# A change to a kernel

A Trainium2 kernel in raw Bass. Each change is traced through the code before it is run; then its result is given, and at the end why.

## The inputs

From the reference program:

~~~python
kernel_name = 'mk_perceiver_d1_seqx_r4_e09b77'
~~~

The reference program's inputs, by name, type and shape:

~~~text
x: float32 [16, 64, 512]
ctx_2048: float32 [16, 1601, 512]
L0_xattn_q_w: float32 [512, 512]
L0_xattn_q_b: float32 [512]
L0_xattn_k_w: float32 [512, 512]
L0_xattn_k_b: float32 [512]
L0_xattn_v_w: float32 [512, 512]
L0_xattn_v_b: float32 [512]
L0_xattn_k_img_w: float32 [512, 512]
L0_xattn_k_img_b: float32 [512]
L0_xattn_v_img_w: float32 [512, 512]
L0_xattn_v_img_b: float32 [512]
L0_xattn_o_w: float32 [512, 512]
L0_xattn_o_b: float32 [512]
L0_xattn_norm_q_w: float32 [512]
L0_xattn_norm_k_w: float32 [512]
L0_xattn_norm_k_img_w: float32 [512]
L0_attn_w_q: float32 [512, 512]
L0_attn_w_k: float32 [512, 512]
L0_attn_w_v: float32 [512, 512]
L0_attn_w_o: float32 [512, 512]
L0_ffn_SU_ug: float32 [512]
L0_ffn_SU_dp: float32 [2048]
L0_ffn_Wscale_ug: float32 [4096]
L0_ffn_Wscale_dp: float32 [512]
L0_ffn_W_up: float32 [2048, 512]
L0_ffn_W_gate: float32 [2048, 512]
L0_ffn_W_down: float32 [512, 2048]
~~~

## The kernel

This version passes the check below. Parts that the changes do not touch are left out, as marked.

~~~python
from contextlib import ExitStack
import concourse.bass as bass
from concourse import mybir
ALU = mybir.AluOpType
ACT = mybir.ActivationFunctionType
F32 = mybir.dt.float32
F32R = mybir.dt.float32r
BF16 = mybir.dt.bfloat16
AX_X = mybir.AxisListType.X
P = 128
D = 512
C = D // P
B = 16
L = 64
NT = B * L // P
T = B * L
HD = 32
NP = 8
# ... lines 19 to 21 left out
UNITS = TXT // TU + 1
TILES = 3
KEYS = TXT + IU
INTER = 2048
NF = INTER // P
RND = 12582912.0
SM_SCALE = float(HD) ** -0.5
class Count:
    def __init__(self, eng, sem):
        self.eng, self.sem, self.base, self.n = eng, sem, 0, 0
    def step(self, ins):
        ins.then_inc(self.sem, 1)
        self.n += 1
    def settle(self):
        self.eng.wait_ge(self.sem, self.base + self.n)
def wait_from(eng, sem, value):
    if isinstance(value, int) and value <= 0:
        return
    eng.wait_ge(sem, value)
def unit_shape(u):
    return (TU, TU // TILES, u * TU) if u < UNITS - 1 else (IU, IU // TILES, TXT)
def layernorm(dve, me, src, dst, stats, mv, rstd, src_done, var_done, rstd_done, dst_done=None):
# ... lines 44 to 59 left out
def build_queries(nc, io, keep):
    with ExitStack() as ctx:
        def sb(name, shape, dt=F32):
            return ctx.enter_context(nc.sbuf_tensor(name, shape, dt))
        def ps(name):
            return ctx.enter_context(nc.psum_tensor(name, [P, 512], F32))
        def sem(name):
            return ctx.enter_context(nc.semaphore(name))
        x = sb("a_x", [P, NT, D])
        raw = sb("a_raw", [P, 2, C * D])
# ... lines 70 to 72 left out
        ident = sb("a_ident", [P, P])
        stats = sb("a_stats", [P, NT, 6])
        mv = sb("a_mv", [P, NT, 2])
        rstd = sb("a_rstd", [P, NT, 2])
        mhalf = sb("a_mhalf", [P, NT])
        xnT = sb("a_xnT", [P, 2, C, P])
        q = sb("a_q", [P, NT, D])
        junk = sb("a_junk", [P, D])
# ... lines 81 to 88 stand in the diff
        raw_in = [sem("a_raw_in0"), sem("a_raw_in1")]
        hi_done, lo_done = sem("a_hi_done"), sem("a_lo_done")
        dve_self, pool_self = sem("a_dve_self"), sem("a_pool_self")
        var_done, rstd_done, xn_done = sem("a_var_done"), sem("a_rstd_done"), sem("a_xn_done")
# ... lines 93 to 99 stand in the diff
            @block.sync
            def _(sp):
                sp.dma_start(x[:], io["x"]).then_inc(x_in, 16)
                sp.dma_start(ident[:], io["ident"]).then_inc(small_in, 16)
# ... lines 104 to 112 left out
                for c in range(C):
                    for half in range(2):
                        for v in range(2):
                            sp.wait_ge(qh_done, n + 1)
# ... lines 117 to 126 stand in the diff
                me.step(pool.memset(mhalf[:], -0.5))
                me.settle()
                pool.wait_ge(var_done, 1)
                pool.tensor_tensor(rstd[:, :, 0], rstd[:, :, 1], mhalf[:], ALU.pow).then_inc(rstd_done, 1)
                for n in range(4):
                    pool.wait_ge(hi_done, n + 1)
                    pool.tensor_tensor(keep["w_lo"][:, n, :], raw[:, n % 2, :],
                                       keep["w_hi"][:, n, :].bitcast(F32), ALU.subtract).then_inc(lo_done, 1)
                pool.wait_ge(ssq_done, 1)
                pool.tensor_tensor(rq[:, :, 0], rq[:, :, 1], mhalf[:], ALU.pow).then_inc(rq_done, 1)
            @block.scalar
            def _(act):
# ... lines 139 to 149 left out
                for c in range(C):
                    for half in range(2):
                        for v in range(2):
# ... lines 153 to 162 stand in the diff
            def _(dve):
                me = Count(dve, dve_self)
                dve.wait_ge(x_in, 16)
                layernorm(dve, me, x, x, stats, mv, rstd, None, var_done, rstd_done, xn_done)
# ... lines 167 to 180 left out
                for t in range(NT):
                    dve.tensor_scalar(q[:, t, :], q[:, t, :], rq[:, t, 0:1], None, ALU.mult).then_inc(q_done, 1)
                dve.wait_ge(w_done, 1)
                n = 0
                for c in range(C):
# ... lines 186 to 193 stand in the diff
            def _(pe):
                pe.wait_ge(small_in, 48)
# ... lines 196 to 225 left out
def build_cross(nc, io, keep):
    w_hi = keep["w_hi"][:].rearrange("p w (c n) -> p w c n", c=C)
    w_lo = keep["w_lo"][:].rearrange("p w (c n) -> p w c n", c=C)
    with ExitStack() as ctx:
        def sb(name, shape, dt=F32):
            return ctx.enter_context(nc.sbuf_tensor(name, shape, dt))
        def ps(name):
            return ctx.enter_context(nc.psum_tensor(name, [P, 512], F32))
        def sem(name):
            return ctx.enter_context(nc.semaphore(name))
        raw = sb("b_raw", [P, C * TU])
        hi = [sb("b_hi0", [P, C * TU], F32R), sb("b_hi1", [P, C * TU], F32R)]
        lo = [sb("b_lo0", [P, C * TU], F32R), sb("b_lo1", [P, C * TU], F32R)]
# ... lines 239 to 251 left out
        ident = sb("b_ident", [P, P])
        ones = sb("b_ones", [P, P])
# ... lines 254 to 257 left out
        mhalf = sb("b_mhalf", [P, TILES])
# ... lines 259 to 268 left out
        o_ps = ps("b_o")
        const_in, ctx_in, q_in, o_out = sem("b_const_in"), sem("b_ctx_in"), sem("b_q_in"), sem("b_o_out")
        hi_done, lo_done, zeroed = sem("b_hi_done"), sem("b_lo_done"), sem("b_zeroed")
# ... lines 272 to 274 left out
        v_mm, v_done, s_mm, s_done = sem("b_v_mm"), sem("b_v_done"), sem("b_s_mm"), sem("b_s_done")
# ... lines 276 to 279 left out
        dve_self, pool_self = sem("b_dve_self"), sem("b_pool_self")
        TT = (UNITS - 1) * TILES
        GROUPS = [(p, t0, 4) for p in range(NP) for t0 in range(0, TT, 4)] + [(p, TT, TILES) for p in range(NP)]
        NG = len(GROUPS)
# ... lines 284 to 286 left out
        LATE = NP - C
        def copied(eng, b, n):
            if n in by_act:
                eng.wait_ge(pta_done, len(by_act) * b + by_act.index(n) + 1)
            else:
                eng.wait_ge(ptv_done, len(by_dve) * b + by_dve.index(n) + 1)
# ... lines 293 to 295 left out
        with nc.Block() as block:
# ... lines 297 to 314 left out
                def step(b, last=False):
                    for u in range(2, UNITS):
                        load(b, u)
                    if not last:
                        load(b + 1, 0)
                    load_q(b, 1)
                    if not last:
                        load(b + 1, 1)
                        load_q(b + 1, 0)
                    sp.wait_ge(oT_done, b + 1)
                    sp.nop(nofuse=True)
                    sp.dma_start(keep["o_spill"][:, :, bass.ds(b * L, L)],
                                 oT[:].rearrange("p (c n) -> p c n", c=C)).then_inc(o_out, 16)
# ... lines 328 to 337 left out
            def _(pool):
# ... lines 339 to 341 left out
                pool.memset(mhalf[:], -0.5).then_inc(zeroed, 1)
                pool.wait_ge(zeroed, 4)
# ... lines 344 to 353 stand in the diff
                def step(b, bb, last=False):
# ... lines 355 to 364 stand in the diff
                        for oc in (2, 3):
                            pool.wait_ge(pool_self, 3 * g + oc - 1)
                            pool.wait_ge(sq_done, C * g + oc + 1)
                            ins = pool.tensor_tensor(ssum[:, 0:n], ssum[:, 0:n], sq[:, oc % 2, 0:n], ALU.add)
# ... lines 369 to 374 stand in the diff
                    pool.wait_ge(ratio_done, b + 1)
                    pool.wait_ge(eimg_done, NP * (b + 1))
                    pool.tensor_tensor(S[:, :, TXT:TXT + IMG], S[:, :, TXT:TXT + IMG],
                                       ratio[:].unsqueeze(2).broadcast_to([P, NP, IMG]), ALU.mult).then_inc(pimg_done, 1)
# ... lines 379 to 388 left out
            def _(act):
                def keys(b, u, oc):
# ... lines 391 to 395 left out
                    nc.scalar.activation(kh[:, oc, 0:n], k_ps[oc % 2][:, 0:n], ACT.Identity,
                                         bias=bias).then_inc(kh_done, 1)
                    if oc >= 2:
                        act.wait_ge(pool_self, 3 * g + 1)
                    else:
# ... lines 401 to 406 stand in the diff
                                         accum_out=sums[:, v, p:p + 1]).then_inc(eimg_done if v else etxt_done, 1)
                def finish(b):
# ... lines 409 to 411 left out
                    for n in by_act:
                        p, t0, k = GROUPS[n]
                        m = tile_shape(t0)[0]
                        act.wait_ge(pt_mm, NG * b + n + 1)
                        act.wait_ge(pv_mm, NG * b + n - 1)
                        nc.scalar.copy(pt[n % 2][0:m, 0:k, :],
                                       pt_ps[n % 4][0:m, 0:k * P].rearrange("p (k n) -> p k n", k=k)).then_inc(pta_done, 1)
# ... lines 419 to 441 stand in the diff
            @block.vector
            def _(dve):
                def keys(b, u, oc):
# ... lines 445 to 543 left out
            def _(pe):
                def keys(b, u, slot):
# ... lines 546 to 551 left out
                    pe.wait_ge(lo_done, g + 1)
                    for oc in range(C):
                        if u:
                            scores(b, u - 1, oc)
# ... lines 556 to 563 stand in the diff
                            pe.matmul(out, w_hi[:, w, c, o], h[:, c, :], start=c == 0, stop=False)
# ... lines 565 to 567 left out
                def values(b, u, slot, t):
                    g = UNITS * b + u
                    n, m, _ = unit_shape(u)
                    h = hi[slot][:, 0:C * n].rearrange("p (c n) -> p c n", c=C)
                    l = lo[slot][:, 0:C * n].rearrange("p (c n) -> p c n", c=C)
# ... lines 573 to 580 stand in the diff
                        pe.matmul(out, h[:, c, k], w_hi[:, w, c, :], start=c == 0, stop=False)
                        pe.matmul(out, h[:, c, k], w_lo[:, w, c, :], start=False, stop=False)
                        last = pe.matmul(out, l[:, c, k], w_hi[:, w, c, :], start=False, stop=c == C - 1)
                    last.then_inc(v_mm, 1)
# ... lines 585 to 667 left out
def build_self(nc, io, keep):
    with ExitStack() as ctx:
        def sb(name, shape, dt=F32):
            return ctx.enter_context(nc.sbuf_tensor(name, shape, dt))
        def ps(name):
            return ctx.enter_context(nc.psum_tensor(name, [P, 512], F32))
        def sem(name):
            return ctx.enter_context(nc.semaphore(name))
        x = keep["x"]
        attnT = sb("c_attnT", [P, C, T])
        xn = sb("c_xn", [P, NT, D])
        qT = sb("c_qT", [P, C, T])
        kT = sb("c_kT", [P, C, T])
        V = sb("c_V", [P, NT, D])
        wo = sb("c_wo", [P, C, D])
# ... lines 683 to 689 stand in the diff
        wscale = sb("c_wscale", [P, 4])
        ident = sb("c_ident", [P, P])
        identb = sb("c_identb", [P, P], BF16)
        ones = sb("c_ones", [P, P])
        mask = sb("c_mask", [P, L])
        block4 = sb("c_block4", [P, 4])
        mhalf = sb("c_mhalf", [P, NT])
        stats = sb("c_stats", [P, NT, 6])
        mv = sb("c_mv", [P, NT, 2])
        rstd = sb("c_rstd", [P, NT, 2])
# ... lines 700 to 712 left out
        t_ps = [ps("c_t0"), ps("c_t1")]
# ... lines 714 to 722 stand in the diff
        xq_done, xqT_mm, xqT_done = sem("c_xq_done"), sem("c_xqT_mm"), sem("c_xqT_done")
        diag_done, row_mm, row_done = sem("c_diag_done"), sem("c_row_mm"), sem("c_row_done")
        qk_mm, qk_done, v_mm, v_done = sem("c_qk_mm"), sem("c_qk_done"), sem("c_v_mm"), sem("c_v_done")
        qd_done, s_mm, s_done = sem("c_qd_done"), sem("c_s_mm"), sem("c_s_done")
        shift_done, exp_done, p_done = sem("c_shift_done"), sem("c_exp_done"), sem("c_p_done")
# ... lines 728 to 739 stand in the diff
                if half == 0 and t >= 1:
                    act.wait_ge(pv_mm, t)
                src = t_ps[half][:, :].rearrange("p (h n) -> p h n", h=8)
                for bb in range(2):
                    rows = slice(bb * L, (bb + 1) * L)
                    nc.scalar.copy(ptb[rows, half * 8:half * 8 + 8, bb, :], src[rows]).then_inc(pt_done, 1)
            act.wait_ge(pv_mm, t + 1)
            nc.scalar.copy(xn[:, t, :], o_ps[t % 2][:, :]).then_inc(o_done, 1)
# ... lines 748 to 778 stand in the diff
                    if t >= 1:
                        pool.wait_ge(s_mm, 2 * t)
                    for bb in range(2):
                        at = t * P + bb * L
                        pool.tensor_tensor(qd[:, bb, :, :, :].rearrange("p c e (h n) -> p c (e h) n", h=2),
                                           qT[:, :, at:at + L].unsqueeze(2).broadcast_to([P, C, 4, L]),
                                           block4[:].unsqueeze(1).unsqueeze(3).broadcast_to([P, C, 4, L]),
                                           ALU.mult).then_inc(qd_done, 1)
            @block.scalar
            def _(act):
# ... lines 789 to 798 stand in the diff
                        nc.scalar.copy(xqT[:, :, t * P:(t + 1) * P],
                                       t_ps[t % 2][:, 0:256].bitcast(BF16).rearrange("p (c n) -> p c n", c=C)
# ... lines 801 to 814 left out
            def _(dve):
# ... lines 816 to 832 left out
                dve.wait_ge(const_in, N_CONST)
                me.step(dve.tensor_tensor(vbs[:], vb[:, 0, :], vb[:, 1, :], ALU.add))
                me.settle()
# ... lines 836 to 856 stand in the diff
                for t in range(NT):
# ... lines 858 to 887 left out
                def probs(t):
                    slot = t % 2
                    s = S[:, slot, :, :, :].rearrange("p a b n -> p (a b) n")
                    dve.wait_ge(exp_done, t + 1)
                    me.step(dve.tensor_reduce(ssum[:, slot, :], s, AX_X, ALU.add))
                    me.settle()
                    me.step(dve.reciprocal(ssum[:, slot, :], ssum[:, slot, :]))
                    me.settle()
                    dve.tensor_tensor(s, s, ssum[:, slot, :].unsqueeze(2).broadcast_to([P, 2 * NP, L]),
# ... lines 897 to 905 stand in the diff
                    dve.wait_ge(y_mm, t + 1)
                    dve.scalar_tensor_tensor(out=x[:, t, :], in0=m_ps[t % 2][:, :], scalar=dq[:, t:t + 1], in1=x[:, t, :],
                                             op0=ALU.mult, op1=ALU.add).then_inc(x2_done, 1)
            @block.tensor
            def _(pe):
# ... lines 911 to 924 stand in the diff
                        pe.wait_ge(xq_done, n0 + t + 1)
# ... lines 926 to 1002 left out
def build_down(nc, io, keep):
    with ExitStack() as ctx:
        def sb(name, shape, dt=F32):
            return ctx.enter_context(nc.sbuf_tensor(name, shape, dt))
        def sem(name):
            return ctx.enter_context(nc.semaphore(name))
# ... lines 1009 to 1021 stand in the diff
                eng.wait_ge(sum_done, stage)
                eng.wait_ge(diff_done, stage)
            src, dst = wd[stage % 2], wd[(stage + 1) % 2]
# ... lines 1025 to 1029 left out
            ins.then_inc(done, 1)
        with nc.Block() as block:
            @block.sync
# ... lines 1033 to 1080 stand in the diff
        def sb(name, shape, dt=F32):
            return ctx.enter_context(nc.sbuf_tensor(name, shape, dt))
        def sem(name):
            return ctx.enter_context(nc.semaphore(name))
        x = keep["x"]
        xn = sb("z_xn", [P, NT, D])
        z_hi = sb("z_hi", [P, C, T], F32R)
        z_lo = sb("z_lo", [P, C, T], F32R)
        ident = sb("z_ident", [P, P])
# ... lines 1090 to 1092 left out
        mhalf = sb("z_mhalf", [P, NT])
        stats = sb("z_stats", [P, NT, 6])
        mv = sb("z_mv", [P, NT, 2])
        rstd = sb("z_rstd", [P, NT, 2])
        t_ps = [ctx.enter_context(nc.psum_tensor(f"z_t{i}", [P, 512], F32)) for i in range(4)]
        m_ps = [ctx.enter_context(nc.psum_tensor(f"z_m{i}", [P, 512], F32)) for i in range(4)]
        const_in, hadr_done, dve_self, zeroed = sem("z_const_in"), sem("z_hadr_done"), sem("z_dve_self"), sem("z_zeroed")
        var_done, rstd_done, xn_done = sem("z_var_done"), sem("z_rstd_done"), sem("z_xn_done")
        zT_mm, zh_done, zl_done = sem("z_zT_mm"), sem("z_zh_done"), sem("z_zl_done")
        y_mm, yh_done, yl_done = sem("z_y_mm"), sem("z_yh_done"), sem("z_yl_done")
# ... lines 1103 to 1105 left out
            def _(sp):
                for name, t in (("ident", ident), ("had", had), ("su_ug_cols", su)):
                    sp.dma_start(t[:], io[name]).then_inc(const_in, 16)
            @block.gpsimd
            def _(pool):
                pool.memset(mhalf[:], -0.5).then_inc(zeroed, 1)
                pool.wait_ge(zeroed, 1)
                pool.wait_ge(var_done, 1)
                pool.tensor_tensor(rstd[:, :, 0], rstd[:, :, 1], mhalf[:], ALU.pow).then_inc(rstd_done, 1)
            @block.scalar
            def _(act):
                act.wait_ge(const_in, 48)
                nc.scalar.copy(hadr[:], had[:]).then_inc(hadr_done, 1)
                for n, (c, half) in enumerate(GROUPS):
                    act.wait_ge(zT_mm, n + 1)
                    nc.scalar.activation(z_hi[:, c, half * 512:(half + 1) * 512], t_ps[n % 4][:, :], ACT.Copy,
                                         scale=su[:, c:c + 1]).then_inc(zh_done, 1)
                for n, (c, half) in enumerate(GROUPS):
                    act.wait_ge(y_mm, n + 1)
                    nc.scalar.copy(keep["y_hi"][:, c, half * 512:(half + 1) * 512], m_ps[n % 4][:, :]).then_inc(yh_done, 1)
# ... lines 1126 to 1161 left out
def build_ffn(nc, io, keep, out):
    HALF = T // 2
    with ExitStack() as ctx:
        def sb(name, shape, dt=F32):
            return ctx.enter_context(nc.sbuf_tensor(name, shape, dt))
        def sem(name):
            return ctx.enter_context(nc.semaphore(name))
        x, y_hi, y_lo = keep["x"], keep["y_hi"], keep["y_lo"]
        wraw = [sb(f"f_wraw{i}", [P, 2 * C * P]) for i in range(2)]
        whi = [sb(f"f_whi{i}", [P, 2, C, P], F32R) for i in range(2)]
        wlo = [sb(f"f_wlo{i}", [P, 2, C, P], F32R) for i in range(2)]
        h = sb("f_h", [P, 2, HALF])
# ... lines 1174 to 1191 stand in the diff
            act.wait_ge(h_done, n + 1)
            if half:
                act.wait_ge(y_mm, 4)
            nc.scalar.copy(h_hi[:, f, :], h[:, n % 2, :]).then_inc(hhi_done, 1)
        with nc.Block() as block:
# ... lines 1197 to 1214 stand in the diff
                for n in range(2 * NF):
                    pool.wait_ge(w_in[n % 2], 16 * (n // 2 + 1))
                    if n >= 2:
                        pool.wait_ge(u_mm, n - 1)
                    pool.tensor_copy(whi[n % 2][:].rearrange("p a c n -> p (a c n)"), wraw[n % 2][:]).then_inc(whi_done, 1)
                    pool.wait_ge(whi_done, n + 1)
                    pool.tensor_tensor(wlo[n % 2][:].rearrange("p a c n -> p (a c n)"), wraw[n % 2][:],
                                       whi[n % 2][:].rearrange("p a c n -> p (a c n)").bitcast(F32),
                                       ALU.subtract).then_inc(wlo_done, 1)
            @block.scalar
            def _(act):
                act.wait_ge(scales_done, 1)
                for half in range(2):
                    for f in range(NF):
                        n = half * NF + f
                        act.wait_ge(g_mm, n + 1)
                        if n >= 2:
# ... lines 1232 to 1243 stand in the diff
                    n = half * NF + f
# ... lines 1245 to 1249 left out
                for half in range(2):
                    for f in range(NF):
# ... lines 1252 to 1254 left out
                        dve.scalar_tensor_tensor(out=h[:, n % 2, :], in0=u_ps[n % 2][:, :], scalar=scales[:, 0, f:f + 1],
# ... lines 1256 to 1266 stand in the diff
                for half in range(2):
                    cols = slice(half * HALF, (half + 1) * HALF)
                    for f in range(NF):
                        n = half * NF + f
                        pe.wait_ge(wlo_done, n + 1)
                        for which, bank, done, mm in ((1, g_ps, gate_done, g_mm), (0, u_ps, h_done, u_mm)):
                            if n >= 2:
                                pe.wait_ge(done, n - 1)
                            for c in range(C):
                                pe.matmul(bank[n % 2][:, :], whi[n % 2][:, which, c, :], y_hi[:, c, cols], start=c == 0, stop=False)
                                pe.matmul(bank[n % 2][:, :], whi[n % 2][:, which, c, :], y_lo[:, c, cols], start=False, stop=False)
                                last = pe.matmul(bank[n % 2][:, :], wlo[n % 2][:, which, c, :], y_hi[:, c, cols],
# ... lines 1279 to 1285 stand in the diff
                            pe.wait_ge(y_done, n - 1)
                        tok = slice(t * P, (t + 1) * P)
                        for f in range(NF):
                            pe.matmul(y_ps[n % 2][:, :], h_hi[:, f, tok], wd_hi[:, f, :], start=f == 0, stop=False)
                            pe.matmul(y_ps[n % 2][:, :], h_hi[:, f, tok], wd_lo[:, f, :], start=False, stop=False)
                            last = pe.matmul(y_ps[n % 2][:, :], h_lo[:, f, tok], wd_hi[:, f, :], start=False, stop=f == NF - 1)
                        last.then_inc(y_mm, 1)
# ... lines 1293 to 1299 stand in the diff
        keep["w_hi"] = ctx.enter_context(nc.sbuf_tensor("w_hi", [P, 4, C * D], F32R))
        keep["w_lo"] = ctx.enter_context(nc.sbuf_tensor("w_lo", [P, 4, C * D], F32R))
        build_queries(nc, io, keep)
# ... lines 1303 to 1305 left out
    with ExitStack() as ctx:
        keep["x"] = ctx.enter_context(nc.sbuf_tensor("x", [P, NT, D], F32))
        build_self(nc, io, keep)
        keep["y_hi"] = ctx.enter_context(nc.sbuf_tensor("y_hi", [P, C, T], F32R))
        keep["y_lo"] = ctx.enter_context(nc.sbuf_tensor("y_lo", [P, C, T], F32R))
# ... lines 1311 to 1363 left out
    arrays, io = {}, {}
# ... lines 1365 to 1367 left out
        io[name] = nc.dram_tensor(f"in_{name}", a.shape, mybir.dt.from_np(a.dtype), kind="ExternalInput").ap()
# ... lines 1369 to 1373 left out
~~~

## The check

Each version is built for the chip and then run in the instruction-level simulator with its race detector on. The run must end, and the outputs must be finite and agree with the reference within bounds. A version can fail by a data race, a semaphore race, a deadlock, NaN or inf, wrong values, a read of memory that it has not written, or a refusal by the build. The simulator fills memory that was never written with NaN and refuses most reads of bytes that still belong to an earlier tile.

## Change 1, to the kernel above

~~~diff
--- before.py
+++ after.py
@@ -81,8 +81,8 @@
         ssq = sb("a_ssq", [P, NT])
         rq = sb("a_rq", [P, NT, 2])
         wqk = sb("a_wqk", [P, 2, C])
-        qh = sb("a_qh", [P, 2, 512], F32R)
-        ql = sb("a_ql", [P, 2, 512], F32R)
+        qh = sb("a_qh", [P, 4, 512], F32R)
+        ql = sb("a_ql", [P, 4, 512], F32R)
         t_ps = [ps("a_t0"), ps("a_t1")]
         q_ps = [ps("a_q0"), ps("a_q1")]
         x_in, small_in, wq_in = sem("a_x_in"), sem("a_small_in"), sem("a_wq_in")
@@ -93,7 +93,7 @@
         xT_mm, xT_done, q_mm = sem("a_xT_mm"), sem("a_xT_done"), sem("a_q_mm")
         ssq_done, rq_done, q_done = sem("a_ssq_done"), sem("a_rq_done"), sem("a_q_done")
         qT_mm, qh_done, ql_done = sem("a_qT_mm"), sem("a_qh_done"), sem("a_ql_done")
-        spilled = [sem("a_spilled0"), sem("a_spilled1")]
+        spilled = [sem(f"a_spilled{n}") for n in range(4)]
         w_done = sem("a_w_done")
         weights = ["k_w", "v_w", "k_img_w", "v_img_w"]
         with nc.Block() as block:
@@ -117,10 +117,10 @@
                             sp.wait_ge(ql_done, n + 1)
                             for part, src in enumerate((qh, ql)):
                                 sp.dma_start(keep["q_spill"][v, part, :, c, half * 512:(half + 1) * 512],
-                                             src[:, n % 2, :].bitcast(F32)).then_inc(spilled[n % 2], 16)
+                                             src[:, n % 4, :].bitcast(F32)).then_inc(spilled[n % 4], 16)
                             n += 1
                 for done in spilled:
-                    sp.wait_ge(done, 16 * n)
+                    sp.wait_ge(done, 8 * n)
             @block.gpsimd
             def _(pool):
                 me = Count(pool, pool_self)
@@ -153,10 +153,10 @@
                             act.wait_ge(qT_mm, n // 2 + 1)
                             if n % 2:
                                 act.wait_ge(ql_done, n)
-                            if n >= 2:
-                                act.wait_ge(spilled[n % 2], 32 * (n // 2))
-                                act.wait_ge(ql_done, n - 1)
-                            nc.scalar.activation(qh[:, n % 2, :], t_ps[(n // 2) % 2][:, :], ACT.Copy,
+                            if n >= 4:
+                                act.wait_ge(spilled[n % 4], 32 * (n // 4))
+                                act.wait_ge(ql_done, n - 3)
+                            nc.scalar.activation(qh[:, n % 4, :], t_ps[(n // 2) % 2][:, :], ACT.Copy,
                                                  scale=wqk[:, v, c:c + 1]).then_inc(qh_done, 1)
                             n += 1
             @block.vector
@@ -186,8 +186,8 @@
                     for half in range(2):
                         for v in range(2):
                             dve.wait_ge(qh_done, n + 1)
-                            dve.scalar_tensor_tensor(out=ql[:, n % 2, :], in0=t_ps[(n // 2) % 2][:, :],
-                                                     scalar=wqk[:, v, c:c + 1], in1=qh[:, n % 2, :].bitcast(F32),
+                            dve.scalar_tensor_tensor(out=ql[:, n % 4, :], in0=t_ps[(n // 2) % 2][:, :],
+                                                     scalar=wqk[:, v, c:c + 1], in1=qh[:, n % 4, :].bitcast(F32),
                                                      op0=ALU.mult, op1=ALU.subtract).then_inc(ql_done, 1)
                             n += 1
             @block.tensor
@@ -344,10 +344,6 @@
                 def split(b, u, slot):
                     g = UNITS * b + u
                     n = unit_shape(u)[0] * C
-                    pool.wait_ge(ctx_in, 16 * (g + 1))
-                    wait_from(pool, v_mm, TILES * (g - 1))
-                    pool.nop(nofuse=True)
-                    pool.tensor_copy(hi[slot][:, 0:n], raw[:, 0:n]).then_inc(hi_done, 1)
                     pool.wait_ge(hi_done, g + 1)
                     pool.tensor_tensor(lo[slot][:, 0:n], raw[:, 0:n], hi[slot][:, 0:n].bitcast(F32),
                                        ALU.subtract).then_inc(lo_done, 1)
@@ -355,10 +351,6 @@
                     for u in range(UNITS):
                         g = UNITS * b + u
                         n, m, _ = unit_shape(u)
-                        if u + 1 < UNITS:
-                            split(b, u + 1, (UNITS * bb + u + 1) % 2)
-                        elif not last:
-                            split(b + 1, 0, (UNITS * bb + u + 1) % 2)
                         pool.wait_ge(sq_done, C * g + 2)
                         wait_from(pool, norm_mm, g)
                         pool.tensor_tensor(ssum[:, 0:n], sq[:, 0, 0:n], sq[:, 1, 0:n], ALU.add).then_inc(pool_self, 1)
@@ -369,6 +361,10 @@
                             ins.then_inc(pool_self, 1)
                         if u == 0 and not (isinstance(b, int) and b == 0):
                             scale_img(b - 1)
+                        if u + 1 < UNITS:
+                            split(b, u + 1, (UNITS * bb + u + 1) % 2)
+                        elif not last:
+                            split(b + 1, 0, (UNITS * bb + u + 1) % 2)
                         pool.wait_ge(ms_done, g + 1)
                         pool.tensor_tensor(ms[0:m, 1, :], ms[0:m, 0, :], mhalf[0:m, :], ALU.pow).then_inc(r_done, 1)
                 def scale_img(b):
@@ -401,6 +397,12 @@
                         wait_from(act, pool_self, 3 * g)
                     nc.scalar.activation(sq[:, oc % 2, 0:n], k_ps[oc % 2][:, 0:n], ACT.Square,
                                          bias=bias).then_inc(sq_done, 1)
+                def high(b, u, slot):
+                    g = UNITS * b + u
+                    n = unit_shape(u)[0] * C
+                    act.wait_ge(ctx_in, 16 * (g + 1))
+                    wait_from(act, v_mm, TILES * (g - 1))
+                    nc.scalar.copy(hi[slot][:, 0:n], raw[:, 0:n]).then_inc(hi_done, 1)
                 def exp(b, v, p):
                     cols = slice(0, TXT) if v == 0 else slice(TXT, TXT + IMG)
                     nc.scalar.activation(S[:, p, cols], S[:, p, cols], ACT.Exp, bias=nm[:, v, p:p + 1],
@@ -419,23 +421,31 @@
                     act.wait_ge(rs_mm, b + 1)
                     wait_from(act, oT_done, b)
                     nc.scalar.copy(rs_b[:], n_ps[:, 0:C * L]).then_inc(rs_done, 1)
-                def step(b):
+                def step(b, bb, last=False):
                     first = isinstance(b, int) and b == 0
                     for u in range(UNITS):
                         for oc in range(C):
                             keys(b, u, oc)
                             if u == 0 and not first:
-                                exp(b - 1, 0, LATE + oc) if LATE + oc < NP else None
+                                exp(b - 1, 0, LATE + oc)
+                        if u + 1 < UNITS:
+                            high(b, u + 1, (UNITS * bb + u + 1) % 2)
+                        elif not last:
+                            high(b + 1, 0, (UNITS * bb + u + 1) % 2)
                         if u == 0 and not first:
                             finish(b - 1)
                     act.wait_ge(max_done, 2 * b + 1)
                     for p in range(LATE):
                         exp(b, 0, p)
                 act.wait_ge(const_in, 80)
-                step(0)
-                step(1)
-                with act.Fori(2, B) as b:
-                    step(b)
+                high(0, 0, 0)
+                step(0, 0)
+                step(1, 1)
+                with act.Fori(1, B // 2 - 1) as i:
+                    step(2 * i, 0)
+                    step(2 * i + 1, 1)
+                step(B - 2, 0)
+                step(B - 1, 1, last=True)
                 for p in range(LATE, NP):
                     exp(B - 1, 0, p)
                 finish(B - 1)
@@ -556,8 +566,6 @@
                         elif not (isinstance(b, int) and b == 0):
                             scores(b - 1, UNITS - 1, oc)
                         wait_from(pe, kl_done, C * g + oc - 1)
-                        if u == 0 and oc < 2 and not (isinstance(b, int) and b < 2):
-                            copied(pe, b - 2, NG - 2 + oc)
                         out = k_ps[oc % 2][:, 0:n]
                         o = slice(oc * P, (oc + 1) * P)
                         for c in range(C):
@@ -573,8 +581,6 @@
                     w = 2 * (u // (UNITS - 1)) + 1
                     bank = (TILES * u + t) % 2
                     wait_from(pe, v_done, TILES * g + (0 if u == 0 and t < 2 else t - 1))
-                    if u == 0 and t < 2 and not (isinstance(b, int) and b == 0):
-                        copied(pe, b - 1, NG - 4 + t)
                     out = v_ps[bank][0:m, :]
                     k = slice(t * m, (t + 1) * m)
                     for c in range(C):
@@ -683,7 +689,7 @@
         ob_row = sb("c_ob_row", [P, D])
         vb = sb("c_vb", [P, 2, C])
         vbs = sb("c_vbs", [P, C])
-        wraw = sb("c_wraw", [P, 2, C * D])
+        wraw = sb("c_wraw", [P, 4, C * D])
         wb = sb("c_wb", [P, 4, C, D], BF16)
         asum = sb("c_asum", [P, 4])
         wmean = sb("c_wmean", [P, 4])
@@ -714,9 +720,9 @@
         m_ps = [ps("c_m0"), ps("c_m1")]
         s_ps = [ps("c_s0"), ps("c_s1")]
         o_ps = [ps("c_o0"), ps("c_o1")]
-        const_in, attn_in = sem("c_const_in"), sem("c_attn_in")
-        w_in = [sem("c_w_in0"), sem("c_w_in1")]
-        dve_self, pool_self, act_self = sem("c_dve_self"), sem("c_pool_self"), sem("c_act_self")
+        const_in, attn_in, x_in = sem("c_const_in"), sem("c_attn_in"), sem("c_x_in")
+        w_in = [sem(f"c_w_in{n}") for n in range(4)]
+        dve_self, act_self, wround_done = sem("c_dve_self"), sem("c_act_self"), sem("c_wround_done")
         abs_done, mean_mm, wscale_done, wb_done = sem("c_abs_done"), sem("c_mean_mm"), sem("c_wscale_done"), sem("c_wb_done")
         vb_done, x1_mm, x1_done = sem("c_vb_done"), sem("c_x1_mm"), sem("c_x1_done")
         zeroed, var_done, rstd_done = sem("c_zeroed"), sem("c_var_done"), sem("c_rstd_done")
@@ -728,12 +734,9 @@
         pt_mm, pt_done, pv_mm, o_done = sem("c_pt_mm"), sem("c_pt_done"), sem("c_pv_mm"), sem("c_o_done")
         y_mm, x2_done = sem("c_y_mm"), sem("c_x2_done")
         bit_weights = ["w_q", "w_k", "w_v", "w_o"]
-        CONSTS = (("ident", ident), ("ones", ones), ("mask", mask), ("v_b_cols", vb), ("o_b_row", ob_row),
-                  ("block4", block4), ("o_w", wo), ("x", x))
+        CONSTS = (("v_b_cols", vb), ("o_w", wo), ("ident", ident), ("ones", ones), ("mask", mask), ("o_b_row", ob_row),
+                  ("block4", block4))
         N_CONST = 16 * len(CONSTS)
-        def norm(pool):
-            pool.wait_ge(var_done, 1)
-            pool.tensor_tensor(rstd[:, :, 0], rstd[:, :, 1], mhalf[:], ALU.pow).then_inc(rstd_done, 1)
         def spread(act, t):
             for half in range(2):
                 act.wait_ge(pt_mm, 2 * t + half + 1)
@@ -748,31 +751,22 @@
         with nc.Block() as block:
             @block.sync
             def _(sp):
+                sp.dma_start(attnT[:], keep["o_spill"]).then_inc(attn_in, 16)
                 for name, t in CONSTS:
                     sp.dma_start(t[:], io[name]).then_inc(const_in, 16)
-                sp.dma_start(attnT[:], keep["o_spill"]).then_inc(attn_in, 16)
-                for n, name in enumerate(bit_weights):
-                    if n >= 2:
-                        sp.wait_ge(wb_done, n - 1)
-                    sp.dma_start(wraw[:, n % 2, :], io[name]).then_inc(w_in[n % 2], 16)
+                for n, name in enumerate(bit_weights[:2]):
+                    sp.dma_start(wraw[:, n, :], io[name]).then_inc(w_in[n], 16)
+                sp.dma_start(x[:], io["x"]).then_inc(x_in, 16)
+                for n, name in enumerate(bit_weights[2:], 2):
+                    sp.dma_start(wraw[:, n, :], io[name]).then_inc(w_in[n], 16)
             @block.gpsimd
             def _(pool):
-                me = Count(pool, pool_self)
                 pool.memset(mhalf[:], -0.5).then_inc(zeroed, 1)
                 pool.memset(ptb[:], 0.0).then_inc(zeroed, 1)
                 pool.wait_ge(zeroed, 2)
                 pool.wait_ge(const_in, N_CONST)
-                for n in range(4):
-                    pool.wait_ge(wscale_done, n // 2 + 1)
-                    w = wraw[:, n % 2, :]
-                    me.step(pool.tensor_scalar(w, w, wscale[:, n:n + 1], RND, ALU.mult, ALU.add))
-                    me.settle()
-                    me.step(pool.tensor_scalar(w, w, RND, 1.0, ALU.subtract, ALU.min))
-                    me.settle()
-                    pool.tensor_scalar(wb[:, n, :, :].rearrange("p c n -> p (c n)"), w, -1.0, None,
-                                       ALU.max).then_inc(wb_done, 1)
-                    if n == 0:
-                        norm(pool)
+                pool.wait_ge(var_done, 1)
+                pool.tensor_tensor(rstd[:, :, 0], rstd[:, :, 1], mhalf[:], ALU.pow).then_inc(rstd_done, 1)
                 for t in range(NT):
                     if t == 0:
                         pool.wait_ge(qk_done, 4 * C)
@@ -789,10 +783,14 @@
                 act.wait_ge(const_in, N_CONST)
                 nc.scalar.copy(identb[:], ident[:]).then_inc(act_self, 1)
                 for n in range(4):
-                    act.wait_ge(w_in[n % 2], 16 * (n // 2 + 1))
+                    act.wait_ge(w_in[n], 16)
                     free = xn[:, 4 * n:4 * n + 4, :] if n < 2 else kT[:, 2 * n - 4:2 * n - 2, :]
-                    junk = free.rearrange("p t n -> p (t n)")
-                    nc.scalar.activation(junk, wraw[:, n % 2, :], ACT.Abs, accum_out=asum[:, n:n + 1]).then_inc(abs_done, 1)
+                    nc.scalar.activation(free.rearrange("p t n -> p (t n)"), wraw[:, n, :], ACT.Abs,
+                                         accum_out=asum[:, n:n + 1]).then_inc(abs_done, 1)
+                for n in range(4):
+                    act.wait_ge(wscale_done, n // 2 + 1)
+                    nc.scalar.activation(wraw[:, n, :], wraw[:, n, :], ACT.Copy, scale=wscale[:, n:n + 1],
+                                         bias=RND).then_inc(wround_done, 1)
                 def transposed(n0):
                     for t in range(NT):
                         act.wait_ge(xqT_mm, n0 + t + 1)
@@ -836,21 +834,31 @@
                 dve.wait_ge(attn_in, 16)
                 for c in range(C):
                     dve.tensor_scalar(attnT[:, c, :], attnT[:, c, :], vbs[:, c:c + 1], None, ALU.add).then_inc(vb_done, 1)
-                for t in range(NT):
-                    me.step(dve.tensor_tensor(x[:, t, :], x[:, t, :], ob_row[:], ALU.add))
-                me.settle()
-                for t in range(NT):
-                    dve.wait_ge(x1_mm, t + 1)
-                    dve.tensor_tensor(x[:, t, :], m_ps[t % 2][:, :], x[:, t, :], ALU.add).then_inc(x1_done, 1)
-                for half in range(2):
+                def means(half):
                     dve.wait_ge(mean_mm, half + 1)
                     ws = slice(2 * half, 2 * half + 2)
                     me.step(dve.tensor_scalar(wmean[:, ws], o_ps[half][:, 0:2], 1.0 / (D * D), 1e-5, ALU.mult, ALU.max))
                     me.settle()
                     dve.reciprocal(wscale[:, ws], wmean[:, ws]).then_inc(wscale_done, 1)
-                    if half == 0:
-                        layernorm(dve, me, x, xn, stats, mv, rstd, x1_done, var_done, rstd_done)
+                means(0)
+                dve.wait_ge(x_in, 16)
+                for t in range(NT):
+                    me.step(dve.tensor_tensor(x[:, t, :], x[:, t, :], ob_row[:], ALU.add))
+                me.settle()
+                for t in range(NT):
+                    if t == 4:
+                        means(1)
+                    dve.wait_ge(x1_mm, t + 1)
+                    dve.tensor_tensor(x[:, t, :], m_ps[t % 2][:, :], x[:, t, :], ALU.add).then_inc(x1_done, 1)
+                    if t % 2:
+                        n = t // 2
+                        dve.wait_ge(wround_done, n + 1)
+                        me.step(dve.tensor_scalar(wraw[:, n, :], wraw[:, n, :], RND, 1.0, ALU.subtract, ALU.min))
                         me.settle()
+                        dve.tensor_scalar(wb[:, n, :, :].rearrange("p c n -> p (c n)"), wraw[:, n, :], -1.0, None,
+                                          ALU.max).then_inc(wb_done, 1)
+                layernorm(dve, me, x, xn, stats, mv, rstd, x1_done, var_done, rstd_done)
+                me.settle()
                 me.step(dve.scalar_tensor_tensor(out=qk_scale[:], in0=wmean[:, 0:1], scalar=SM_SCALE, in1=wmean[:, 1:2],
                                                  op0=ALU.mult, op1=ALU.mult))
                 quantise(xn, 2)
@@ -897,9 +905,7 @@
                                       ALU.mult).then_inc(p_done, 1)
                 for t in range(NT):
                     scores(t)
-                    if t >= 1:
-                        probs(t - 1)
-                probs(NT - 1)
+                    probs(t)
                 dve.wait_ge(o_done, NT)
                 quantise(xn, 3)
                 for t in range(NT):
@@ -911,14 +917,16 @@
                 pe.wait_ge(const_in, N_CONST)
                 pe.wait_ge(vb_done, C)
                 for t in range(NT):
+                    if t in (2, 5):
+                        half = t // 5
+                        pe.wait_ge(abs_done, 2 * half + 2)
+                        pe.matmul(o_ps[half][:, 0:2], ones[:], asum[:, 2 * half:2 * half + 2], start=True,
+                                  stop=True).then_inc(mean_mm, 1)
                     if t >= 2:
                         pe.wait_ge(x1_done, t - 1)
                     for c in range(C):
                         last = pe.matmul(m_ps[t % 2][:, :], attnT[:, c, t * P:(t + 1) * P], wo[:, c, :], start=c == 0, stop=c == C - 1)
                     last.then_inc(x1_mm, 1)
-                for half in range(2):
-                    pe.wait_ge(abs_done, 2 * half + 2)
-                    pe.matmul(o_ps[half][:, 0:2], ones[:], asum[:, 2 * half:2 * half + 2], start=True, stop=True).then_inc(mean_mm, 1)
                 def turn(n0):
                     pe.wait_ge(act_self, 1)
                     for t in range(NT):
@@ -1009,13 +1017,12 @@
         wd = [sb("h_wd0", [P, NF, D]), sb("h_wd1", [P, NF, D])]
         had = sb("h_had", [P, 2, P])
         sud = sb("h_sud", [P, NF])
-        hi = [sb("h_hi0", [P, D], F32R), sb("h_hi1", [P, D], F32R)]
-        lo = [sb("h_lo0", [P, D], F32R), sb("h_lo1", [P, D], F32R)]
+        wt = sb("h_wt", [P, NF, D])
+        wsd = sb("h_wsd", [P, D])
         m_ps = [ctx.enter_context(nc.psum_tensor(f"h_m{i}", [P, 512], F32)) for i in range(2)]
         const_in, wd_in, sud_done = sem("h_const_in"), sem("h_wd_in"), sem("h_sud_done")
         sum_done, diff_done = sem("h_sum_done"), sem("h_diff_done")
-        wd_mm, hi_done, lo_done = sem("h_wd_mm"), sem("h_hi_done"), sem("h_lo_done")
-        spilled = [sem("h_spilled0"), sem("h_spilled1")]
+        wd_mm, wt_done, spilled = sem("h_wd_mm"), sem("h_wt_done"), sem("h_spilled")
         STAGES = NF.bit_length() - 1
         def butterfly(eng, stage, op, done):
             if stage:
@@ -1033,48 +1040,37 @@
             def _(sp):
                 sp.dma_start(had[:], io["had"]).then_inc(const_in, 16)
                 sp.dma_start(sud[:], io["su_dp_cols"]).then_inc(const_in, 16)
+                sp.dma_start(wsd[:], io["ws_dp_row"]).then_inc(const_in, 16)
                 sp.dma_start(wd[0][:], io["w_down"]).then_inc(wd_in, 16)
-                for f in range(NF):
-                    sp.wait_ge(hi_done, f + 1)
-                    sp.wait_ge(lo_done, f + 1)
-                    for part, src in enumerate((hi, lo)):
-                        sp.dma_start(keep["wd_spill"][part, :, f, :], src[f % 2][:].bitcast(F32)).then_inc(spilled[f % 2], 16)
-                for done in spilled:
-                    sp.wait_ge(done, 16 * NF)
+                for f in range(0, NF, 4):
+                    sp.wait_ge(wt_done, f + 4)
+                    sp.dma_start(keep["wd_spill"][:, f:f + 4, :], wt[:, f:f + 4, :]).then_inc(spilled, 16)
+                sp.wait_ge(spilled, 16 * (NF // 4))
             @block.gpsimd
             def _(pool):
                 pool.wait_ge(wd_in, 16)
                 for s in range(STAGES):
                     butterfly(pool, s, ALU.subtract, diff_done)
-            @block.scalar
-            def _(act):
-                act.wait_ge(sud_done, 1)
-                for f in range(NF):
-                    act.wait_ge(wd_mm, f + 1)
-                    if f >= 2:
-                        act.wait_ge(spilled[f % 2], 32 * (f // 2))
-                        act.wait_ge(lo_done, f - 1)
-                    nc.scalar.activation(hi[f % 2][:], m_ps[f % 2][:, :], ACT.Copy, scale=sud[:, f:f + 1]).then_inc(hi_done, 1)
             @block.vector
             def _(dve):
-                dve.wait_ge(const_in, 32)
+                dve.wait_ge(const_in, 48)
                 dve.tensor_scalar(sud[:], sud[:], float(INTER) ** -0.5, None, ALU.mult).then_inc(sud_done, 1)
                 dve.wait_ge(wd_in, 16)
                 for s in range(STAGES):
                     butterfly(dve, s, ALU.add, sum_done)
                 dve.wait_ge(sud_done, 1)
                 for f in range(NF):
-                    dve.wait_ge(hi_done, f + 1)
-                    dve.scalar_tensor_tensor(out=lo[f % 2][:], in0=m_ps[f % 2][:, :], scalar=sud[:, f:f + 1],
-                                             in1=hi[f % 2][:].bitcast(F32), op0=ALU.mult, op1=ALU.subtract).then_inc(lo_done, 1)
+                    dve.wait_ge(wd_mm, f + 1)
+                    dve.scalar_tensor_tensor(out=wt[:, f, :], in0=m_ps[f % 2][:, :], scalar=sud[:, f:f + 1], in1=wsd[:],
+                                             op0=ALU.mult, op1=ALU.mult).then_inc(wt_done, 1)
             @block.tensor
             def _(pe):
-                pe.wait_ge(const_in, 32)
+                pe.wait_ge(const_in, 48)
                 pe.wait_ge(sum_done, STAGES)
                 pe.wait_ge(diff_done, STAGES)
                 for f in range(NF):
                     if f >= 2:
-                        pe.wait_ge(lo_done, f - 1)
+                        pe.wait_ge(wt_done, f - 1)
                     pe.matmul(m_ps[f % 2][:, :], had[:, 0, :], wd[STAGES % 2][:, f, :], start=True, stop=True).then_inc(wd_mm, 1)
 def build_transform(nc, io, keep):
     with ExitStack() as ctx:
@@ -1174,18 +1170,19 @@
         h_hi = sb("f_h_hi", [P, NF, HALF], F32R)
         h_lo = sb("f_h_lo", [P, NF, HALF], F32R)
         scales = sb("f_scales", [P, 2, NF])
-        wsd = sb("f_wsd", [P, D])
         g_ps = [ctx.enter_context(nc.psum_tensor(f"f_g{i}", [P, 512], F32)) for i in range(2)]
         u_ps = [ctx.enter_context(nc.psum_tensor(f"f_u{i}", [P, 512], F32)) for i in range(2)]
         y_ps = [ctx.enter_context(nc.psum_tensor(f"f_y{i}", [P, 512], F32)) for i in range(2)]
         wd_hi = sb("f_wd_hi", [P, NF, D], F32R)
         wd_lo = sb("f_wd_lo", [P, NF, D], F32R)
+        wdraw = sb("f_wdraw", [P, D])
         wd_in = sem("f_wd_in")
+        wdhi_done, wdlo_done = sem("f_wdhi_done"), sem("f_wdlo_done")
         const_in, scales_done = sem("f_const_in"), sem("f_scales_done")
         w_in = [sem("f_w_in0"), sem("f_w_in1")]
         whi_done, wlo_done, g_mm, u_mm = sem("f_whi_done"), sem("f_wlo_done"), sem("f_g_mm"), sem("f_u_mm")
         gate_done, h_done, hhi_done, hlo_done = sem("f_gate_done"), sem("f_h_done"), sem("f_hhi_done"), sem("f_hlo_done")
-        y_mm, dve_self, y_done, stored = sem("f_y_mm"), sem("f_dve_self"), sem("f_y_done"), sem("f_stored")
+        y_mm, y_done, stored = sem("f_y_mm"), sem("f_y_done"), sem("f_stored")
         out_t = out.rearrange("b l d -> (b l) d").rearrange("(t p) d -> p t d", p=P)
         def high(act, half, f):
             n = half * NF + f
@@ -1197,18 +1194,21 @@
             @block.sync
             def _(sp):
                 sp.dma_start(scales[:], io["ws_ug_cols"]).then_inc(const_in, 16)
-                sp.dma_start(wsd[:], io["ws_dp_row"]).then_inc(const_in, 16)
-                for part, dst in enumerate((wd_hi, wd_lo)):
-                    sp.dma_start(dst[:].bitcast(F32), keep["wd_spill"][part]).then_inc(wd_in, 16)
-                for half in range(2):
-                    for f in range(NF):
-                        n = half * NF + f
-                        if n >= 2:
-                            sp.wait_ge(wlo_done, n - 1)
-                        sp.dma_start(wraw[n % 2][:], io["w_up_gate"][f]).then_inc(w_in[n % 2], 16)
-                    for t in range(4 * half, 4 * half + 4):
-                        sp.wait_ge(y_done, t + 1)
-                        sp.dma_start(out_t[:, t, :], x[:, t, :]).then_inc(stored, 16)
+                for n in range(2 * NF):
+                    if n >= 2:
+                        sp.wait_ge(wlo_done, n - 1)
+                    sp.dma_start(wraw[n % 2][:], io["w_up_gate"][n % NF]).then_inc(w_in[n % 2], 16)
+                    if n < NF:
+                        if n >= 1:
+                            sp.wait_ge(wdlo_done, n)
+                        sp.dma_start(wdraw[:], keep["wd_spill"][:, n, :]).then_inc(wd_in, 16)
+                    if n == NF + 2:
+                        for t in range(4):
+                            sp.wait_ge(y_done, t + 1)
+                            sp.dma_start(out_t[:, t, :], x[:, t, :]).then_inc(stored, 16)
+                for t in range(4, NT):
+                    sp.wait_ge(y_done, t + 1)
+                    sp.dma_start(out_t[:, t, :], x[:, t, :]).then_inc(stored, 16)
                 sp.wait_ge(stored, 16 * NT)
             @block.gpsimd
             def _(pool):
@@ -1232,12 +1232,15 @@
                             act.wait_ge(hlo_done, n - 1)
                         nc.scalar.activation(h[:, n % 2, :], g_ps[n % 2][:, :], ACT.Silu, scale=scales[:, 1, f:f + 1]
                                              ).then_inc(gate_done, 1)
-                        if n >= 1 and f >= 1:
+                        if f >= 1:
                             high(act, half, f - 1)
+                        if half == 0:
+                            act.wait_ge(wd_in, 16 * (f + 1))
+                            nc.scalar.copy(wd_hi[:, f, :], wdraw[:]).then_inc(wdhi_done, 1)
                     high(act, half, NF - 1)
             @block.vector
             def _(dve):
-                dve.wait_ge(const_in, 32)
+                dve.wait_ge(const_in, 16)
                 dve.tensor_scalar(scales[:], scales[:], float(D) ** -0.5, None, ALU.mult).then_inc(scales_done, 1)
                 dve.wait_ge(scales_done, 1)
                 def low(half, f):
@@ -1256,11 +1259,13 @@
                                                  in1=h[:, n % 2, :], op0=ALU.mult, op1=ALU.mult).then_inc(h_done, 1)
                         if f >= 1:
                             low(half, f - 1)
+                        if half == 0:
+                            dve.wait_ge(wdhi_done, f + 1)
+                            dve.tensor_tensor(wd_lo[:, f, :], wdraw[:], wd_hi[:, f, :].bitcast(F32),
+                                              ALU.subtract).then_inc(wdlo_done, 1)
                     low(half, NF - 1)
                     for t in range(4 * half, 4 * half + 4):
                         dve.wait_ge(y_mm, t + 1)
-                        dve.tensor_tensor(y_ps[t % 2][:, :], y_ps[t % 2][:, :], wsd[:], ALU.mult).then_inc(dve_self, 1)
-                        dve.wait_ge(dve_self, t + 1)
                         dve.tensor_tensor(x[:, t, :], y_ps[t % 2][:, :], x[:, t, :], ALU.add).then_inc(y_done, 1)
             @block.tensor
             def _(pe):
@@ -1279,7 +1284,7 @@
                                                  start=False, stop=c == C - 1)
                             last.then_inc(mm, 1)
                     pe.wait_ge(hlo_done, (half + 1) * NF)
-                    pe.wait_ge(wd_in, 32)
+                    pe.wait_ge(wdlo_done, NF)
                     for t in range(4):
                         n = 4 * half + t
                         if n >= 2:
@@ -1293,7 +1298,7 @@
 def build(nc, io, out, until=None):
     def dram(name, shape):
         return nc.dram_tensor(name, shape, F32, kind="Internal").ap()
-    keep = {"q_spill": dram("q_spill", [2, 2, P, C, T]), "wd_spill": dram("wd_spill", [2, P, NF, D]),
+    keep = {"q_spill": dram("q_spill", [2, 2, P, C, T]), "wd_spill": dram("wd_spill", [P, NF, D]),
             "o_spill": out if until == "cross" else dram("o_spill", [P, C, T])}
     build_down(nc, io, keep)
     with ExitStack() as ctx:
~~~

### Trace

1. Hunks in order.
- Queries: `qh`, `ql` go from 2 to 4 slots, with four `spilled` semaphores and final wait `8 * n`.
- Cross: the `hi` copy moves from Pool `split` to ACT `high`; Pool's `split` moves after `scale_img`; ACT steps in pairs; two `copied` waits in PE disappear.
- Self: `wraw` has 4 slots, with four `w_in` and a separate `x_in`; rounding moves from Pool to ACT and DVE; mean matmuls move to t = 2 and 5; `probs(t)` follows `scores(t)`.
- Down: `hi`/`lo` are replaced by one `wt` premultiplied by `wsd`; `wd_spill` is [P, NF, D].

2. Queries. n runs 0..15. Each `spilled[n % 4]` receives 4 rounds of 2 DMAs of 16, which is 128, and `8 * n` at n = 16 is 128. At n = 4 ACT waits `spilled[0]` for 32 and `ql_done` for 1, so slot 0 of `qh` is free of both its DMA and its DVE reader. At n = 15 it waits 96 and 12; both match. DVE writes `ql[n % 4]` after `qh_done` n+1, which carries the spill wait.
Does the weaker `ql_done, n - 3` open a collision on `t_ps`? Odd n still waits `ql_done, n`. For even n, ACT already waited `ql_done, n - 1` at n-1, and DVE n-1 is in the other bank. Closed.

3. Cross, memory order of the split. `high` waits `ctx_in` 16(g+1) and `v_mm` TILES(g-1), then writes `hi[slot]`. The last readers of `hi` for unit g-2 are `values` matmuls, counted by `v_mm`; Pool's reading of `hi` for g-2 is covered because PE waited `lo_done` before those matmuls. Pool writes `lo[slot]` after `hi_done` g+1, so both the DMA into `raw` and the release of `lo` reach it through ACT. The wait before SP reloads `raw` is left out; `lo_done` still follows both reads of `raw`. Writing F32R from ACT is also what `qh` does with an activation, so rounding is performed by the write.

4. Cross, slots and trips. ACT runs `high(0,0,0)`, steps 0 and 1, the loop i = 1..6 (b = 2..13), then 14 and 15. Slot expressions match Pool's: `(UNITS * bb + u + 1) % 2`, and for b+1, unit 0 after bb = 1 it is 2·UNITS mod 2 = 0. Calls to `high` total UNITS·16, one per unit, with `last=True` omitting the one past the end. LATE = NP - C = 4, so `LATE + oc` is 4..7 and the removed condition was always true.

5. Cross, deadlock. Can `high(b, u+1)` block ACT for something that ACT must do later? The old Pool waited the same `ctx_in` and `v_mm` before its first `ssum` of unit g, and ACT's `keys` with oc >= 2 waits `pool_self, 3 * g + 1`. Thus neither count depended on ACT work after those keys; placing the wait after all four oc adds no cycle.
Pool's `lo` for (b,1) now follows `scale_img(b - 1)`, which needs `ratio_done` and `eimg_done`. ACT's `finish(b - 1)` precedes its `keys(b,1)`, and that finish waits `pt_mm` and `rs_mm`, so the softmax of b-1 must already complete before keys of unit 1 are evacuated. The DVE body is left out, but a `ratio` that depended on unit 1 would already have been circular. No cycle appears.

6. Cross, removed `copied` waits. They guarded the k and v banks against transposes still being read. The removed indices, b-2 before `keys(b,0)` and b-1 before `values(b,0)`, place the transposes of b-1 between these two. Then `keys(b,1)` would be the first to reuse the k banks, and its printed wait is only `kl_done`. So the earlier protection of that reuse had to come from another wait, most plausibly each P·V matmul waiting for its copied group on PE, ahead of later PE work. That PE code is left out, so this is supported but not closed by a printed line. It remains the riskiest removal.

7. Self, loads. `wraw` gets one DMA per slot with its own semaphore, and ACT waits 16 each. CONSTS has 7 entries and N_CONST follows; x is guarded by `dve.wait_ge(x_in, 16)` before the `ob_row` add. Growth is 16 KiB; several buffers are in left-out lines, so the total cannot be formed. Printed large ones (`x`, `attnT`, `xn`, `qT`, `kT`, `V` at 16 KiB each, `wo` 8, `wraw` 32, `wb` 16, `ob_row` 2) give 154 KiB of about 208.

8. Self, the new interleave.
- PE does t = 0, 1, then waits `abs_done` 2 and issues mean 0 (`t // 5` = 0), then t = 2 waits `x1_done` 1.
- DVE has raised `vb_done` before `means(0)`, so PE can start; `mean_mm` 1 needs only ACT's Abs.
- At t = 1 DVE waits `wround_done` 1; ACT has all four Abs (no DVE dependence) and `wscale_done` 1. At t = 3 it waits 2, also allowed by `wscale_done` 1.
- At t = 4 DVE waits `mean_mm` 2. PE has t = 4 behind `x1_done` 3, already met, then at t = 5 issues mean 1 before waiting `x1_done` 4. `wscale_done` becomes 2, then rounds 3 and 4 at t = 5 and 7. No cycle.

9. Self, data. The Abs scratch in `xn` precedes the layernorm write through `abs_done`, `mean_mm` and DVE; the `kT` halves likewise through mean 1. In-place ACT Copy on `wraw` has scale as a [P,1] operand and an immediate bias; the Trainium skill's ScalarE page gives ACTIVATE as `func(scale * in + bias)` by one fused multiply-add, so the sum with RND rounds to an integer. DVE then subtracts RND and clips, with `me.settle()` before the second op. `wb_done` still reaches 4. Pool's `me` is no longer used in its printed body, and the pow waits `var_done`, which DVE raises in layernorm.

10. Self, `probs(t)` after `scores(t)`. It waits `exp_done` t+1, whose input is the shift of t. DVE now releases `p_done` sooner; nothing printed makes exp of t depend on scores of t+1. The ACT loop is left out.

11. Down. `const_in` has three DMAs, 48. PE's f waits `wt_done` f-1, freeing bank f%2. `wt` has a slot per f, so nothing is overwritten. Stores wait 4, 8, 12, 16, and `spilled` ends at 64. The `wsd` factor runs along the output columns D, so moving it before the matmul gives the same product.

12. FFN. SP at n = 1 waits `wdlo_done` 1: DVE f = 0 needs `wraw` 0 and `wdraw` 0, both issued. At n = 15 it waits 15, needing f = 14, whose weights were loaded. ACT copies at f after `wd_in` 16(f+1), with one transfer in flight. DVE's wait on `wdhi_done` comes after `low(f-1)`, whose `high` precedes the copy on ACT. At n = 18 SP waits `y_done` 4; those need half 0 only, and `wraw` 16..18 are already issued. PE waits `wdlo_done` 16 before y. The final sum reads one PSUM operand and x. `wdraw` replaces `wsd` at equal 2 KiB.

13. Weighing. No printed line yields a failure. The riskiest new access is ACT's write of `hi[slot]`, closed by `wait_from(act, v_mm, TILES * (g - 1))`. What stays open is the `copied` removal (B) and the self-stage space (H), both resting on left-out lines. The forecast is a pass.

Verdict before the run: it passes the check (chance of passing: 77 in 100).

### Result

The version passed the check.

## Why change 1 passed

A near version deadlocked:

~~~text
DeadlockException: Deadlock detected!
simulate(): machine quiescent with 47 timeline(s) still parked — deadlock:
  core 0 I-1523: parked on SemWait { wait: SyncWait { sync_type: semaphore, id: 170, ant_name: Some("b_pool_self"), wait_mode: sem_ge_imm, wait_value: Some(1), wait_reg: None }, receive_overhead_ns: 8 }
  core 0 I-2930: parked on SemWait { wait: SyncWait { sync_type: semaphore, id: 143, ant_name: Some("b_sq_done"), wait_mode: sem_ge_imm, wait_value: Some(3), wait_reg: None }, receive_overhead_ns: 7 }
[cut]
~~~

From that version to this one:

~~~diff
--- before.py
+++ after.py
@@ -352,8 +352,4 @@
                         g = UNITS * b + u
                         n, m, _ = unit_shape(u)
-                        if u + 1 < UNITS:
-                            split(b, u + 1, (UNITS * bb + u + 1) % 2)
-                        elif not last:
-                            split(b + 1, 0, (UNITS * bb + u + 1) % 2)
                         pool.wait_ge(sq_done, C * g + 2)
                         wait_from(pool, norm_mm, g)
@@ -366,4 +362,8 @@
                         if u == 0 and not (isinstance(b, int) and b == 0):
                             scale_img(b - 1)
+                        if u + 1 < UNITS:
+                            split(b, u + 1, (UNITS * bb + u + 1) % 2)
+                        elif not last:
+                            split(b + 1, 0, (UNITS * bb + u + 1) % 2)
                         pool.wait_ge(ms_done, g + 1)
                         pool.tensor_tensor(ms[0:m, 1, :], ms[0:m, 0, :], mhalf[0:m, :], ALU.pow).then_inc(r_done, 1)
@@ -835,5 +835,5 @@
                 for c in range(C):
                     dve.tensor_scalar(attnT[:, c, :], attnT[:, c, :], vbs[:, c:c + 1], None, ALU.add).then_inc(vb_done, 1)
-                for half in range(2):
+                def means(half):
                     dve.wait_ge(mean_mm, half + 1)
                     ws = slice(2 * half, 2 * half + 2)
@@ -841,4 +841,5 @@
                     me.settle()
                     dve.reciprocal(wscale[:, ws], wmean[:, ws]).then_inc(wscale_done, 1)
+                means(0)
                 dve.wait_ge(x_in, 16)
                 for t in range(NT):
@@ -846,4 +847,6 @@
                 me.settle()
                 for t in range(NT):
+                    if t == 4:
+                        means(1)
                     dve.wait_ge(x1_mm, t + 1)
                     dve.tensor_tensor(x[:, t, :], m_ps[t % 2][:, :], x[:, t, :], ALU.add).then_inc(x1_done, 1)
@@ -915,6 +918,6 @@
                 pe.wait_ge(vb_done, C)
                 for t in range(NT):
-                    if t in (2, 4):
-                        half = t // 2 - 1
+                    if t in (2, 5):
+                        half = t // 5
                         pe.wait_ge(abs_done, 2 * half + 2)
                         pe.matmul(o_ps[half][:, 0:2], ones[:], asum[:, 2 * half:2 * half + 2], start=True,
~~~

The easiest place to break was the Pool order in cross `step`, once the `hi` copy had moved to ACT. ACT runs `keys(b, u, oc)` for all four `oc` and only then `high(b, u + 1, ...)`. For `oc >= 2` its keys wait `act.wait_ge(pool_self, 3 * g + 1)`. Pool's `split(b, u + 1, ...)` waits `hi_done` for that next unit. It must therefore stand after the first `ssum` addition, which raises `pool_self` to `3 * g + 1`; in the passing version it stands after all three.

The near version has `split` before `pool.wait_ge(sq_done, C * g + 2)`. At g = 0 Pool waits `hi_done` 2, which comes from `high(0, 1, 1)`. ACT, before that call, waits `pool_self` 1 at `oc` = 2. The parked wait `b_pool_self` with value 1 is likely this ACT wait. `b_sq_done` with value 3 needs ACT's third Square, which lies behind it; the printed message names no engine. The cut list does not show a `hi_done` wait.

The diff also removes a second cycle, in the self stage, which the run did not reach. There the near version's DVE waited `mean_mm` 2 before its first `x1_done`, while PE issued the second mean matmul at t = 4, behind its wait for `x1_done` 1 at t = 2. Moving `split` alone would therefore not have been enough; step 8 of the trace follows the repaired order.

The old kernel could put `split` first because Pool itself wrote `hi` there. The rule comes from the code: a wait must not precede, on its engine, an increment that its producer needs.

On a chip. No chip run of this version is shown, and a pass in the simulator leaves that open.

The trace in hindsight. Step 5 gave the cross stage no cycle, and the pass confirms it. It showed that `ctx_in` and `v_mm` do not hold `high` back, but never asked why `split` must follow `ssum`, the order that the near version's reported deadlock turns on.

False: step 6, "its printed wait is only `kl_done`". `pe.wait_ge(lo_done, g + 1)` is printed too, ahead of the `oc` loop.

Step 13 names the write of `hi[slot]` as the riskiest new access; the near version's run points to the Pool order.

Steps 5 and 6 lean on left-out DVE and PE lines, step 7 on an unformed total, step 10 on the left-out ACT loop. The pass settles the space doubt for the build, and the `copied` removal for the simulator only.

To carry over. When a producer moves from one engine to another, list what the new engine waits for before it produces. Check that the old engine, for each of those counts that it raises itself, raises it before it waits for the product.
